# A change to a kernel

A Trainium2 kernel in Tile. Each change is traced through the code before it is run; then its result is given, and at the end why.

## The inputs

The reference program's inputs, by name, type and shape:

~~~text
x: float32 [2, 1024, 256]
cond_2048: float32 [2, 512]
cond_1024: float32 [2, 256]
mask_BxS_ik0: int32 [2, 1024]
mask_BxS_ff1: float32 [2, 1024]
L0_cond_ln_g: float32 [256]
L0_cond_ln_b: float32 [256]
L0_cond_ada_w: float32 [768, 512]
L0_cond_ada_b: float32 [768]
L0_cond_in_proj_w: float32 [1024, 256]
L0_cond_conv_w: float32 [512, 4]
L0_cond_conv_b: float32 [512]
L0_cond_x_proj_w: float32 [96, 512]
L0_cond_dt_proj_w: float32 [512, 64]
L0_cond_dt_proj_b: float32 [512]
L0_cond_A_log: float32 [512, 16]
L0_cond_D_param: float32 [512]
L0_cond_out_proj_w: float32 [256, 512]
L1_cond_norm1_g: float32 [256]
L1_cond_norm1_b: float32 [256]
L1_cond_norm2_g: float32 [256]
L1_cond_norm2_b: float32 [256]
L1_cond_Wx: float32 [512, 256]
L1_cond_bx: float32 [512]
L1_cond_Wz: float32 [512, 256]
L1_cond_bz: float32 [512]
L1_cond_Wf: float32 [256, 512]
L1_cond_bf: float32 [256]
L1_cond_Wada: float32 [768, 512]
L1_cond_bada: float32 [768]
L1_cond_Wc1: float32 [512, 512]
L1_cond_bc1: float32 [512]
L1_cond_Wc2: float32 [512, 512]
L1_cond_bc2: float32 [512]
L1_cond_Wdbc1: float32 [96, 512]
L1_cond_Wdt1: float32 [512, 64]
L1_cond_bdt1: float32 [512]
L1_cond_Alog1: float32 [512, 16]
L1_cond_Dp1: float32 [512]
L1_cond_Wdbc2: float32 [96, 512]
L1_cond_Wdt2: float32 [512, 64]
L1_cond_bdt2: float32 [512]
L1_cond_Alog2: float32 [512, 16]
L1_cond_Dp2: float32 [512]
L2_cond_norm_scale: float32 [256]
L2_cond_norm_bias: float32 [256]
L2_cond_Wq: float32 [256, 256]
L2_cond_bq: float32 [256]
L2_cond_Wk: float32 [256, 256]
L2_cond_bk: float32 [256]
L2_cond_Wv: float32 [256, 256]
L2_cond_bv: float32 [256]
L2_cond_film_emb_W: float32 [512, 512]
L2_cond_film_emb_b: float32 [512]
L2_cond_film_norm_scale: float32 [256]
L2_cond_film_norm_bias: float32 [256]
L2_cond_film_out_W: float32 [256, 256]
L2_cond_film_out_b: float32 [256]
L3_cond_norm_w: float32 [256]
L3_cond_norm_b: float32 [256]
L3_cond_q_w: float32 [256, 256]
L3_cond_q_b: float32 [256]
L3_cond_k_w: float32 [256, 256]
L3_cond_k_b: float32 [256]
L3_cond_v_w: float32 [256, 256]
L3_cond_v_b: float32 [256]
L3_cond_emb_w: float32 [512, 512]
L3_cond_emb_b: float32 [512]
L3_cond_sb_norm_w: float32 [256]
L3_cond_sb_norm_b: float32 [256]
L3_cond_out_w: float32 [256, 256]
L3_cond_out_b: float32 [256]
~~~

## The kernel

This version passes the check below. Parts that the changes do not touch are left out, as marked.

~~~python
from contextlib import ExitStack
import concourse.bass as bass
import concourse.tile as tile
from concourse import mybir
from concourse._compat import with_exitstack
from concourse.bass import ts
from concourse.bass_utils import run_bass_kernel_spmd
from concourse.masks import make_identity
F32 = mybir.dt.float32
I32 = mybir.dt.int32
AF = mybir.ActivationFunctionType
ALU = mybir.AluOpType
AX = mybir.AxisListType
B, T, D, DI, N, R = 2, 1024, 256, 512, 16, 64
H, DH = 16, 16
P = 128
NT = T // P
NS, DS = 4, 32
NK = N // NS
EPS = 1e-5
NEG = -1e30
RATES = (1750, 1750, 1000, 1100, 1250, 1250)
RATES3 = (640, 400)
_COLS = {}
_NCOLS = 0
for _name, _n in (
    ("ln_g0", 2), ("ln_b0", 2), ("ada_b0", 4), ("conv_w", 16), ("conv_b", 4),
    ("dt_b0", 4), ("D0", 4), ("Alog0", 64),
    ("n2g", 2), ("n2b", 2), ("bx", 4), ("bz", 4), ("bc1", 4), ("bc2", 4),
    ("dt_b1", 4), ("dt_b2", 4), ("D1", 4), ("D2", 4), ("Alog1", 64), ("Alog2", 64),
    ("ng2", 2), ("nb2", 2), ("bk2", 2), ("bv2", 2), ("emb_b2", 4), ("fg2", 2), ("fb2", 2),
    ("ng3", 2), ("nb3", 2), ("bq3", 4), ("bk3", 4), ("emb_b3", 4), ("fg3", 2), ("fb3", 2),
    ("mask3", 16),
):
    _COLS[_name] = (_NCOLS, _n)
    _NCOLS += _n
_ROWS = {n: i for i, n in enumerate(("bf1", "bq2", "bo2", "bv3", "bo3"))}
@with_exitstack
def kernel_body(ctx: ExitStack, tc: tile.TileContext, a: dict, out: bass.AP):
    nc = tc.nc
    const = ctx.enter_context(tc.tile_pool(name="const", bufs=1))
    wp = ctx.enter_context(tc.tile_pool(name="wp", bufs=1))
    act = ctx.enter_context(tc.tile_pool(name="act", bufs=15))
    hbp = ctx.enter_context(tc.tile_pool(name="hbp", bufs=8))
    small = ctx.enter_context(tc.tile_pool(name="small", bufs=2))
    dram = ctx.enter_context(tc.tile_pool(name="dram", bufs=1, space=bass.MemoryType.DRAM))
    home = [act]
    def abuf(shape=(P, T), dtype=F32, pool=None):
        return (pool or home[0]).tile(list(shape), dtype, tag="act", name="act_t")
    psum = []
    def wide():
        return psum[-1].tile([P, T], F32, tag="dA", name="dA_t", bufs=2)
    def bank(tag=None):
        tag = tag or mode["bank"]
        return psum[-1].tile([P, 512], F32, tag=tag, name=f"{tag}_t", bufs=banks[tag])
    banks = {"bank": 2, "ys": 2, "av": 1, "sc": 6}
    mode = {"bank": "bank", "part": False, "tail": False, "least": 640}
    def hb():
        return hbp.tile([P, T], F32, tag="hb", name="hb_t")
    def dbuf(shape, name):
        return dram.tile(list(shape), F32, tag=name, name=name)
    work, held = [0], [0]
    def mm(o, w, x, **kw):
        work[0] += x.shape[-1]
        nc.tensor.matmul(o, w, x, **kw)
    def flip(o, x):
        work[0] += P // 2
        nc.tensor.transpose(o, x, ident)
    delayed = []
    def later(slots, what):
        if mode["tail"]:
            what()
        else:
            delayed.append([slots, what])
    def flush(slots=None):
        for v in list(delayed):
            v[0] -= 1
            if slots is None or v[0] <= 0:
                delayed.remove(v)
                v[1]()
    def save(slots, to, t):
        later(slots, lambda: nc.sync.dma_start(to, t))
    cols = const.tile([P, _NCOLS], F32, tag="cols", name="cols")
    nc.sync.dma_start(cols, a["cols"])
    cT = const.tile([P, 4, B], F32, tag="cT", name="cT")
    nc.sync.dma_start(cT, a["condT"])
    mcol_i = const.tile([P, B * NT], I32, tag="mcol_i", name="mcol_i")
    nc.sync.dma_start(mcol_i, a["mask_i_cols"])
    ident = const.tile([P, P], F32, tag="ident", name="ident")
    make_identity(nc, ident)
    ones = const.tile([1, P], F32, tag="ones", name="ones")
    nc.gpsimd.memset(ones, 1.0)
    eps = const.tile([P, 1], F32, tag="eps", name="eps")
    nc.gpsimd.memset(eps, EPS)
    one = const.tile([P, 1], F32, tag="one", name="one")
    nc.gpsimd.memset(one, 1.0)
    blk = const.tile([P, P], F32, tag="blk", name="blk")
# ... lines 98 to 107 left out
    fold = const.tile([P, DS], F32, tag="fold", name="fold")
    nc.vector.tensor_reduce(fold, ident.rearrange("p (c n) -> p c n", n=NS), AX.X, ALU.add)
    keep = const.tile([P, B * NT], F32, tag="keep", name="keep")
    nc.vector.tensor_scalar(keep, mcol_i, 1.0, None, ALU.not_equal)
    def col(name, i=0, n=1):
        at, size = _COLS[name]
        assert i + n <= size
        return cols[:, at + i : at + i + n]
    def row(name):
        t = small.tile([P, D], F32, tag="row", name="row", bufs=1)
        nc.sync.dma_start(t, a["rows"][0, ts(_ROWS[name], D)].partition_broadcast(P))
        return t
    negA = []
    for i in range(3):
        t = const.tile([P, 64], F32, tag=f"negA{i}", name=f"negA{i}")
        nc.scalar.activation(t, col(f"Alog{i}", 0, 64), AF.Exp)
        nc.vector.tensor_scalar_mul(t, t, -1.0)
        negA.append(t)
    sc = const.tile([P, 4, B], F32, tag="sc", name="sc")
    nc.scalar.activation(sc, cT, AF.Silu)
    nc.scalar.preload_act_table_set("natural_log_exp_and_others")
    def small_t(shape, tag, bufs=2):
        return small.tile(list(shape), F32, tag=tag, name=tag, bufs=bufs)
    def load_k(name, width):
        tiles = []
        for k in range(4):
            t = abuf((P, width))
            nc.sync.dma_start(t, a[name][ts(k, P), :width])
            tiles.append(t)
        return tiles
    def cond_cols(w, bias, n, aff):
        o = const.tile([P, n, B], F32, tag=f"cc_{bias}", name=f"cc_{bias}")
        held[0] += 1
        ps = bank()
        for c in range(n):
            for k in range(4):
                mm(
                    ps[:, c * B : (c + 1) * B], w[k][:, ts(c, P)], sc[:, k, :],
                    start=(k == 0), stop=(k == 3),
                )
# ... lines 148 to 154 left out
    def cond_rows(w, scb, brow, at, b, name, res):
        def make():
            ps = bank()
            for k in range(4):
                mm(ps[:, :D], scb[:, k, b, :], w[k][:, at : at + D], start=(k == 0), stop=False)
            mm(ps[:, :D], ones, brow[:, at : at + D], start=False, stop=True)
            return ps
        def use(ps):
            o = const.tile([P, D], F32, tag=name, name=name)
            nc.scalar.copy(o, ps[:, :D])
            res.append(o)
        return make, use
    def affine(mod, scale_at, shift_at, g, bias, name):
        s = const.tile([P, 2, B], F32, tag=f"{name}s", name=f"{name}s")
        o = const.tile([P, 2, B], F32, tag=f"{name}o", name=f"{name}o")
        for c in range(2):
            nc.vector.tensor_scalar(
                s[:, c, :], mod[:, scale_at + c, :], 1.0, None, ALU.add
            )
            nc.vector.scalar_tensor_tensor(
                o[:, c, :], s[:, c, :], col(bias, c), mod[:, shift_at + c, :], ALU.mult, ALU.add
            )
            nc.vector.tensor_scalar(s[:, c, :], s[:, c, :], col(g, c), None, ALU.mult)
        return s, o
    def spread_cond():
        scb = abuf((P, 4, B, P))
        nc.scalar.copy(scb, sc.unsqueeze(3).to_broadcast([P, 4, B, P]))
        return scb
    cond = {"gate1": [], "s1": [], "o1": []}
    def cond_first():
        w = load_k("ada_w0", 2 * D)
        for _ in cond_cols(w, "ada_b0", 4, (2, 0, "ln_g0", "ln_b0", "aff0")):
            pass
        def gates():
            scb = spread_cond()
            brow, w = abuf((1, D)), abuf((P, 4, D))
            nc.sync.dma_start(brow, a["ada_row0"][:, 2 * D :])
            nc.sync.dma_start(
                w, a["ada_w0"][:, 2 * D :].rearrange("(k p) m -> p k m", p=P)
            )
# ... lines 195 to 203 left out
    def cond_later():
        scb = spread_cond()
        brow = abuf((1, 3 * D))
        nc.sync.dma_start(brow, a["ada_row1"])
        w = load_k("ada_w1", 3 * D)
        g1 = abuf((P, 2, D))
        nc.sync.dma_start(g1[:, 0, :], a["norm1_g"].partition_broadcast(P))
        nc.sync.dma_start(g1[:, 1, :], a["norm1_b"].partition_broadcast(P))
        yield 5 * T
        made = []
# ... lines 214 to 220 left out
        for b in range(B):
# ... lines 222 to 226 left out
            nc.gpsimd.tensor_tensor(s, s, g1[:, 0, :], ALU.mult)
            cond["s1"].append(s)
            cond["o1"].append(o)
            yield
    def cond_last():
        for i in (2, 3):
            w = load_k(f"emb_w{i}", 2 * D)
            yield 4 * T
            yield from cond_cols(
                w, f"emb_b{i}", 4, (0, 2, f"fg{i}", f"fb{i}", f"aff{i}")
            )
            yield
    def weight(name, k, width, at=0, k0=0, slots=0, tag=None):
        t = wp.tile(
            [P, k, width], F32, tag=tag or f"w{k * width}", name=f"w_{name}",
            bufs=4 if tag is None and k * width == 1024 else 1,
        )
        src = a[name].rearrange("(k p) m -> p k m", p=P)[:, k0 : k0 + k, at : at + width]
        if slots:
            save(slots, t, src)
        else:
            nc.sync.dma_start(t, src)
        return t
    def weight64(name, slots=0):
        t = wp.tile([R, DI], F32, tag="dt", name=f"w_{name}")
        if slots:
            save(slots, t, a[name])
        else:
            nc.sync.dma_start(t, a[name])
        return t
    def positions(src, i):
        return src[ts(i, 512), :].rearrange("(t p) d -> p t d", p=P)
    def pipe(*pairs):
        waiting = []
        for make, use in pairs:
            if len(waiting) == banks["bank"]:
                last = waiting.pop(0)
                last[0](last[1])
                held[0] -= 1
                if mode["part"]:
                    yield
            waiting.append((use, make()))
            held[0] += 1
            yield
        for use, ps in waiting:
            use(ps)
            held[0] -= 1
            yield
    def stats(src, mv):
        for j in range(4):
            st = small_t((P, 6), "st", 4)
            nc.vector.bn_stats(st, src[:, j, :])
            nc.vector.bn_aggr(mv[:, j, :], st)
    def root(mv):
        r = small_t((P, mv.shape[1]), "rstd", 4)
        nc.scalar.activation(r, mv[:, :, 1], AF.Ln, bias=eps)
        nc.scalar.activation(r, r, AF.Exp, scale=-0.5)
        return r
    def refine(mv, r):
        q = small_t((P, mv.shape[1]), "newt", 4)
        nc.vector.scalar_tensor_tensor(q, mv[:, :, 1], EPS, r, ALU.add, ALU.mult)
        nc.vector.tensor_tensor(q, q, r, ALU.mult)
        nc.vector.tensor_scalar(q, q, -0.5, 1.5, ALU.mult, ALU.add)
        nc.vector.tensor_tensor(r, r, q, ALU.mult)
        nc.vector.scalar_tensor_tensor(q, mv[:, :, 0], -1.0, r, ALU.mult, ALU.mult)
        return q
    def scaled(src, r, q):
        o = abuf((P, 4, D))
        for j in range(4):
            nc.scalar.activation(
                o[:, j, :], src[:, j, :], AF.Identity,
                bias=q[:, j : j + 1], scale=r[:, j : j + 1],
            )
        return o
    def normed(src, res):
        mv = small_t((P, 4 * len(src), 2), "mv", 4)
        for i, t in enumerate(src):
            stats(t, mv[:, ts(i, 4), :])
            yield
        r = root(mv)
        yield mode["least"] * 3 // 2
        q = refine(mv, r)
        yield
        for i, t in enumerate(src):
            res.append(scaled(t, r[:, ts(i, 4)], q[:, ts(i, 4)]))
            yield
    def silu(t):
        nc.scalar.activation(t, t, AF.Silu)
        nc.scalar.preload_act_table_set("natural_log_exp_and_others")
    def channels(src, dst, func, scale, bias, halves=(0, 1)):
        def turn(i, c):
            ps = bank()
            for j in range(4):
                flip(ps[:, ts(j, P)], src[halves.index(i)][:, j, ts(c, P)])
            return ps
        def take(i, c, ps):
            nc.scalar.activation(
                dst[c][:, ts(i, 512)], ps, AF.Identity, bias=bias(c), scale=scale(c)
            )
# ... lines 326 to 334 left out
    def project(w, src, m, ch, ps=None):
        ps = bank() if ps is None else ps
        n = len(src)
        for k in range(n):
            mm(
                ps, w[k // 2][:, k % 2, ts(m, P)], src[k][:, ts(ch, 512)],
                start=(k == 0), stop=(k == n - 1),
            )
        return ps
    def projected(w, src, func, bias, res, keep=True, to=None, count=None):
        def take(m, ch, ps):
            if ch == 0:
                res.append(abuf())
            kw = {} if bias is None else {"bias": bias(m)}
            nc.scalar.activation(res[-1][:, ts(ch, 512)], ps, AF.Identity, **kw)
        def leave(m):
            if func is AF.Silu:
                silu(res[-1])
            if to is not None:
                save(2, to[ts(m, P), :], res[-1])
            if not keep:
                res.pop()
            if count is not None:
                later(2, lambda: count.append(m))
        def ended(m, ch, ps):
            take(m, ch, ps)
            held[0] -= 1
            if ch == 1:
                if func is AF.Silu:
                    yield
                leave(m)
                yield
        waiting = []
        for m in range(4):
            for ch in range(2):
                if len(waiting) == banks["bank"]:
                    yield from ended(*waiting.pop(0))
                waiting.append((m, ch, project(w, src, m, ch)))
                held[0] += 1
                yield
        for v in waiting:
            yield from ended(*v)
    def by_position(w, src, t2, bias=None):
        ps = bank().rearrange("p (t d) -> p t d", t=2)
        n = len(src)
        for i in range(2):
            for k in range(n):
                mm(
                    ps[:, i, :], src[k][:, ts(2 * t2 + i, P)], w[:, k, :],
                    start=(k == 0), stop=(bias is None and k == n - 1),
                )
            if bias is not None:
                mm(ps[:, i, :], ones, bias[0:1, :], start=False, stop=True)
        return ps
    def twice(v, n=2):
        return v.unsqueeze(1).to_broadcast([P, n, D])
    def diag(v, name=None, out=None):
        t = small_t((P, P), name) if out is None else out
        nc.scalar.activation(t, ident, AF.Identity, scale=v)
        return t
    def ssm_inputs(key, u, w_xp, w_dt, dt_b, st):
        dbl = abuf((R + 2 * N, T))
        def low(ch):
            ps = bank()
            for k in range(4):
                mm(
                    ps[: R + 2 * N, :], w_xp[:, k, :], u[k][:, ts(ch, 512)],
                    start=(k == 0), stop=(k == 3),
                )
            return ps
        def take(ch, ps):
            nc.scalar.copy(dbl[:, ts(ch, 512)], ps[: R + 2 * N, :])
# ... lines 407 to 423 left out
        def high(d, ch):
            held[0] += 1
            ps = bank()
            mm(ps, w_dt[:, ts(d, P)], dbl[:R, ts(ch, 512)], start=True, stop=True)
            return ps
        def parts(d, ch, ps, dt, dtu):
            held[0] -= 1
            nc.scalar.activation(dt[:, ts(ch, 512)], ps, AF.Abs, bias=col(dt_b, d))
            if key == "00" and d == 0:
                nc.vector.tensor_scalar(
                    dtu[:, ts(ch, 512)], ps, col(dt_b, d), 0.0, ALU.add, ALU.max
                )
            else:
                nc.scalar.activation(dtu[:, ts(ch, 512)], ps, AF.Relu, bias=col(dt_b, d))
        def both(d, o, x, y, op):
            if key == "00" and d == 0:
                nc.vector.tensor_tensor(o[:, :512], x[:, :512], y[:, :512], op)
                nc.gpsimd.tensor_tensor(o[:, 512:], x[:, 512:], y[:, 512:], op)
            else:
                nc.gpsimd.tensor_tensor(o, x, y, op)
# ... lines 444 to 466 left out
    def layer0(b, st):
# ... lines 468 to 486 left out
        def smooth(m):
            nc.scalar.activation(u[m], u[m], AF.Silu)
            save(2, st["u"][ts(m, P), :], u[m])
# ... lines 490 to 508 left out
        for m in range(4 if b else 0):
# ... lines 510 to 512 left out
            def conv(ch):
                ps = bank()
                for j in range(4):
                    lag = j if ch == 0 else 0
                    mm(
                        ps[:, lag:], dg[3 - j], xin[:, 512 * ch + lag - j : 512 * ch + 512 - j],
                        start=(j == 0), stop=(j == 3),
                    )
                return ps
            def shifted(ch, ps):
                nc.scalar.activation(t[:, ts(ch, 512)], ps, AF.Identity, bias=col("conv_b", m))
# ... lines 524 to 530 left out
            save(2, st["u"][ts(m, P), :], t)
            u.append(t)
        yield from ssm_inputs(f"0{b}", u, w_xp, w_dt, "dt_b0", st)
        yield from projected(
            w_in[1:], xn, AF.Silu, None, [], False, st["g"], st["gates"]
        )
    def layer1(b, st1, st2):
        mz = []
        xn = []
        def way(i):
            return [weight(f"c{i}_w", 2, DI, 0, k) for k in (0, 2)]
        def one_way(i, st, wz):
            w_xp, w_dt = weight(f"xp_w{i}", 4, R + 2 * N, slots=2), weight64(f"dt_w{i}", 2)
            st["u"] = dbuf((DI, T), f"u{i}{b}")
            z = []
            yield from projected(
                wz, mz, AF.Identity, lambda m: col(f"bc{i}", m), z, True, st["u"]
            )
            yield from ssm_inputs(f"{i}{b}", z, w_xp, w_dt, f"dt_b{i}", st)
        def first():
            xt = yield from halves_of(x_of[1][b])
            w_z, w_x = [[weight("xz_w", 2, DI, at)] for at in (DI, 0)]
            st1["x"] = dbuf((T, D), f"x1{b}")
            skip = []
            yield from normed(xt, skip)
            for v in skip:
                nc.vector.tensor_tensor(v, v, twice(cond["s1"][b], 4), ALU.mult)
                nc.gpsimd.tensor_tensor(v, v, twice(cond["o1"][b], 4), ALU.add)
                yield
            o = []
            yield from normed(skip, o)
            for i, v in enumerate(skip):
                nc.gpsimd.tensor_tensor(v, v, twice(cond["gate1"][b], 4), ALU.mult)
                nc.gpsimd.tensor_tensor(xt[i], xt[i], v, ALU.add)
                save(3, positions(st1["x"], i), xt[i])
                yield
            xn.extend(abuf() for _ in range(2))
            yield from channels(
                o, xn, AF.Identity, lambda c: col("n2g", c), lambda c: col("n2b", c)
            )
            yield from projected(
                w_z, xn, AF.Identity, lambda m: col("bz", m), mz
            )
            wz1 = way(1)
            st2["g"] = dbuf((DI, T), f"g1{b}")
            yield from projected(
                w_x, xn, AF.Silu, lambda m: col("bx", m), [], False, st2["g"], st2["gates"]
            )
            wz2.append(way(2))
            yield from one_way(1, st1, wz1)
        def second():
            yield from one_way(2, st2, wz2[0])
        wz2 = []
        return first(), second()
    def load_src(src, bias, halves=(0, 1)):
        far = bias is not None and mode["tail"]
        xt = [abuf((P, 4, D)) for _ in halves]
        for i, t in zip(halves, xt):
            nc.sync.dma_start(t, positions(src, i))
            if far:
                nc.gpsimd.tensor_tensor(t, t, twice(bias, 4), ALU.add)
        return xt, None if far else bias
    def residual(y, w, xt, bias, dst, t2s=range(NT // 2)):
        def use(t2, ps):
            xr = xt[(t2 - t2s[0]) // 2][:, ts(t2 % 2, 2), :]
            nc.vector.tensor_tensor(xr, xr, ps, ALU.add)
            if dst is not None:
                save(2, dst[ts(t2, 2 * P), :].rearrange("(t p) d -> p t d", p=P), xr)
        return pipe(*(
            (lambda t2=t2: by_position(w, y, t2, bias), lambda ps, t2=t2: use(t2, ps))
            for t2 in t2s
        ))
    x_of = {n: [[] for _ in range(B)] for n in (1, 2, 3)}
    class Behind:
        def __init__(self):
            self.queue = []
            self.soon = []
            self.credit = 0
        def add(self, *steps):
            self.queue.extend(steps)
        def first(self, steps, slots):
            self.soon.append([slots, steps])
        def step(self):
            while self.queue or self.soon:
                if self.soon and self.soon[0][0] <= 0 and (held[0] == 0 or not self.queue):
                    self.queue.insert(0, self.soon.pop(0)[1])
                if not self.queue:
                    return 0
                at = work[0]
                try:
                    least = next(self.queue[0])
                    return max(work[0] - at, least or mode["least"])
                except StopIteration:
                    self.queue.pop(0)
            return 0
        def slot(self, columns):
            flush(1)
            for v in self.soon:
                v[0] -= 1
            self.credit = min(self.credit + columns, 2 * T)
            while (self.queue or self.soon) and self.credit > 0:
                cost = self.step()
                if not cost:
                    break
                self.credit -= cost
        def until(self, done):
            while not done():
                if delayed:
                    flush()
                    continue
                for v in self.soon:
                    v[0] = 0
                assert self.queue or self.soon
                self.step()
    behind = Behind()
    class Scan:
        def __init__(self, key, nA, Dp, rev, gate, add=None):
            self.st = {"key": key, "have": [], "gates": []}
            self.nA, self.Dp, self.rev, self.gate, self.add = nA, Dp, rev, gate, add
            self.bc = [[None] * NK, [None] * NK]
            self.sp, self.ys, self.rest = {}, {}, {}
        def load_bc(self, k):
            for w in range(2):
                t = bcp.tile([P, T], F32, tag="bc", name="bc")
                at = w * N + k * NS
                nc.sync.dma_start(
                    t,
                    self.st["bc"][at : at + NS, :].unsqueeze(0).to_broadcast([DS, NS, T]),
                )
                self.bc[w][k] = t
        def load_spread(self, c, w):
            behind.until(lambda: len(self.st["have"]) > c // 4)
            t = spread.tile([P, T], F32, tag=f"sp{w}", name=f"sp{w}")
            nc.sync.dma_start(
                t,
                self.st["dt"][w, c * DS : (c + 1) * DS, :]
                .unsqueeze(1).to_broadcast([DS, NS, T]),
            )
            self.sp[c, w] = t
        def load_rest(self, d):
            srcs = {"u": self.st["u"]}
            if self.add is not None:
                srcs["y"] = self.add.st["y"]
            self.rest[d] = {"D": diag(col(self.Dp, d), "dgD")}
            for key, src in srcs.items():
                t = fin.tile([P, T], F32, tag=f"f{key}", name=f"f{key}")
                nc.sync.dma_start(t, src[ts(d, P), :])
                self.rest[d][key] = t
        def halves(self, dram_t, d, cp):
            return [dram_t[d * P + 64 * cp : d * P + 64 * cp + 64, ts(ch, 512)] for ch in range(2)]
        def load_gate(self, d, cp):
            if self.gate:
                behind.until(lambda: len(self.st["gates"]) > d)
                t = fin.tile([P, 512], F32, tag="fg", name="fg")
                for ch, src in enumerate(self.halves(self.st["g"], d, cp)):
                    nc.sync.dma_start(t[ts(ch, 64), :], src)
                self.rest[d]["g"] = t
        def decay(self, c, k):
            dA = wide()
            at = c * NK + k
            nc.scalar.activation(dA, self.sp[c, 0], AF.Exp, scale=self.nA[:, at : at + 1])
            return dA
        def inputs(self, c, k):
            e = hb()
            nc.gpsimd.tensor_tensor(e, self.sp[c, 1], self.bc[0][k], ALU.mult)
            return e
        def tile(self, c, k, dA, e):
            far = k % 2 == 1 and c % 2 == 0
            h = e if far else dA
            if self.rev:
                nc.vector.tensor_tensor_scan(
                    h[:, ::-1], dA[:, ::-1], e[:, ::-1], 0.0, ALU.mult, ALU.add
                )
            else:
                nc.vector.tensor_tensor_scan(h, dA, e, 0.0, ALU.mult, ALU.add)
            if far:
                return lambda: nc.gpsimd.tensor_tensor(e, h, self.bc[1][k], ALU.mult)
            nc.vector.tensor_tensor(e, h, self.bc[1][k], ALU.mult)
        def begin(self, d, cp):
            self.ys[d, cp] = bank("ys")
            rest = self.rest[d]
            r = ts(cp, 64)
            for ch in range(2):
                o = self.ys[d, cp][ts(ch, 64), :]
                nc.tensor.matmul(
                    o, rest["D"][r, r], rest["u"][r, ts(ch, 512)], start=True, stop=False
                )
                if self.add is not None:
                    nc.tensor.matmul(
                        o, ident[r, r], rest["y"][r, ts(ch, 512)], start=False, stop=False
                    )
        def fold(self, d, cp, k, es):
            for ch in range(2):
                for j, e in enumerate(es):
                    at = 64 * ch + DS * j
                    nc.tensor.matmul(
                        self.ys[d, cp][at : at + DS, :], fold, e[:, ts(ch, 512)],
                        start=False, stop=(k == NK - 1),
                    )
        def finish(self, d, cp):
            t = yp.tile([P, 512], F32, tag="y", name="y")
            if self.gate:
                nc.vector.tensor_tensor(t, self.ys[d, cp], self.rest[d]["g"], ALU.mult)
            else:
                nc.scalar.copy(t, self.ys[d, cp])
            if "y" not in self.st:
                self.st["y"] = dbuf((DI, T), f"y_{self.st['key']}")
            for ch, dst in enumerate(self.halves(self.st["y"], d, cp)):
                save(1, dst, t[ts(ch, 64), :])
    def chain(scans, rates, early, mid, after):
        pairs = [
            (i, d, cp, k)
            for i in range(len(scans)) for d in range(4) for cp in range(2) for k in range(NK)
        ]
        made = {"decay": {}, "inputs": {}}
        def ahead(n, kind):
            if n < 2 * len(pairs):
                i, d, cp, k = pairs[n // 2]
                made[kind][n] = getattr(scans[i], kind)(4 * d + 2 * cp + n % 2, k)
        def fold(p):
            i, d, cp, k = pairs[p]
            if k == 0:
                scans[i].begin(d, cp)
            scans[i].fold(d, cp, k, [made["inputs"].pop(2 * p + j) for j in range(2)])
        def following(p):
            q = p - pairs[p][3] + NK
            if q < len(pairs):
                i, d, cp, _ = pairs[q]
                return scans[i], 4 * d + 2 * cp
# ... lines 760 to 773 left out
        for p, (i, d, cp, k) in enumerate(pairs):
# ... lines 775 to 794 left out
            ended = pairs[p - 3][:3] if p > 2 and k == 2 else None
            if ended and not scans[ended[0]].gate:
                scans[ended[0]].finish(*ended[1:])
            rest = s.tile(4 * d + 2 * cp, k, made["decay"].pop(2 * p), made["inputs"][2 * p])
# ... lines 799 to 805 left out
            ahead(2 * p + 2, "decay")
            if k == 2 and nxt:
                nxt[0].load_spread(nxt[1] + 1, 0)
            ahead(2 * p + 4, "inputs")
            if rest:
                rest()
            if k == 1 and nxt:
                nxt[0].load_spread(nxt[1] + 1, 1)
            behind.slot(rates[i])
            s.tile(4 * d + 2 * cp + 1, k, made["decay"].pop(2 * p + 1), made["inputs"][2 * p + 1])
            if final and i + 1 < len(scans):
                scans[i + 1].load_bc(k)
        fold(len(pairs) - 1)
        scans[-1].finish(3, 1)
        flush()
    def stylize(b, y, aff, w_o, bias, src, dst, halves=(0, 1), to=None):
# ... lines 822 to 832 left out
        )
        if to is not None:
            to.extend(xt)
    def halves_of(there):
        while not there:
            yield 2 * T
        return list(there)
    def normed_channels(there, g, bias, xn, then=lambda: None):
        xb = yield from halves_of(there)
        o = []
        yield from normed(xb, o)
        then()
        xn.extend(abuf() for _ in range(2))
        yield from channels(o, xn, AF.Identity, lambda c: col(g, c), lambda c: col(bias, c))
    def layer2(b, src, dst):
        w_qk, w_vo = [weight("w2", 2, 2 * D, 2 * i * D) for i in range(2)]
        w_k = [w_qk[:, :, D:]]
        mneg_i, mneg = abuf((P, T), I32), abuf()
        nc.sync.dma_start(mneg_i, a["mask_i"][b].partition_broadcast(P))
        xn = []
        yield from normed_channels(x_of[2][b], "ng2", "nb2", xn)
        nc.vector.tensor_scalar(mneg, mneg_i, 1.0, NEG, ALU.is_equal, ALU.mult)
        kp = [abuf((P, 4, D)) for _ in range(2)]
        for c in range(2):
            kT = abuf()
            def masked(ch, ps):
                nc.vector.scalar_tensor_tensor(
                    kT[:, ts(ch, 512)], ps, col("bk2", c), mneg[:, ts(ch, 512)],
                    ALU.add, ALU.add,
                )
# ... lines 863 to 866 left out
            mx = small_t((P, 1), "kmx")
            nc.vector.tensor_reduce(mx, kT, AX.X, ALU.max, negate=True)
            yield
            sm = small_t((P, 1), "ksm")
# ... lines 871 to 877 left out
            def turned(i):
                ps = bank()
                for j in range(4):
                    flip(ps[:, ts(j, P)], kT[:, ts(4 * i + j, P)])
                return ps
            def put(i, ps):
                nc.scalar.copy(kp[i][:, :, ts(c, P)], ps.rearrange("p (t d) -> p t d", t=4))
# ... lines 885 to 888 left out
        def kept(t2, ps):
            for i in range(2):
                t = 2 * t2 + i
                nc.vector.tensor_scalar(
                    vp[t // 4][:, t % 4, :], ps[:, i, :],
                    keep[:, b * NT + t : b * NT + t + 1], None, ALU.mult,
                )
        yield from pipe(*(
            (lambda t2=t2: by_position(w_vo[:, :, 0:D], xn, t2),
             lambda ps, t2=t2: kept(t2, ps))
            for t2 in range(NT // 2)
        ))
        r_bq2 = row("bq2")
        qT = [abuf() for _ in range(2)]
        rq = small.tile([P, NT, H], F32, tag="rq", name="rq", bufs=1)
        for t2 in range(NT // 2):
            ps = by_position(w_qk[:, :, 0:D], xn, t2)
            held[0] += 1
            yield
            pv = ps.rearrange("p t (h e) -> p (t h) e", e=DH)
            mx = small_t((P, 2 * H), "qmx")
            nc.vector.tensor_tensor(ps, ps, twice(r_bq2), ALU.add)
            nc.vector.tensor_reduce(mx, pv, AX.X, ALU.max)
            q = small_t((P, 2, D), "t2", 1)
            qv = q.rearrange("p t (h e) -> p (t h) e", e=DH)
            nc.vector.tensor_tensor(
                qv, pv, mx.unsqueeze(2).to_broadcast([P, 2 * H, DH]), ALU.subtract
            )
            held[0] -= 1
            yield
            nc.scalar.activation(q, q, AF.Exp)
            yield mode["least"] * 3 // 2
            ps = bank()
            for c in range(2):
                for i in range(2):
                    flip(ps[:, ts(2 * c + i, P)], q[:, i, ts(c, P)])
            rv = rq[:, ts(t2, 2), :].rearrange("p t h -> p (t h)")
            held[0] += 1
            nc.vector.tensor_reduce(rv, qv, AX.X, ALU.add)
            nc.vector.reciprocal(rv, rv)
            yield
            for c in range(2):
                nc.scalar.copy(qT[c][:, ts(t2, 256)], ps[:, ts(c, 256)])
            held[0] -= 1
            yield
        at = small.tile([P, 2, P], F32, tag="at", name="at", bufs=1)
        def inner(c):
            ps = bank()
            for t in range(NT):
                mm(
                    ps[:, :P], vp[t // 4][:, t % 4, ts(c, P)], kp[t // 4][:, t % 4, ts(c, P)],
                    start=(t == 0), stop=(t == NT - 1),
                )
            return ps
        yield from pipe(*(
            (lambda c=c: inner(c),
# ... lines 945 to 950 left out
        def outer(t2):
            ps = bank()
            for i in range(2):
                for c in range(2):
                    mm(
                        ps[:, ts(2 * i + c, P)], qT[c][:, ts(2 * t2 + i, P)], at[:, c, :],
                        start=True, stop=True,
                    )
            return ps
        def divided(t2, ps):
            nc.vector.tensor_tensor(
                y[t2 // 2][:, ts(t2 % 2, 2), :].rearrange("p t (h e) -> p (t h) e", e=DH),
                ps.rearrange("p (h e) -> p h e", e=DH),
                rq[:, ts(t2, 2), :].rearrange("p t h -> p (t h)").unsqueeze(2)
                .to_broadcast([P, 2 * H, DH]),
                ALU.mult,
            )
# ... lines 968 to 972 left out
    def layer3(b, st):
# ... lines 974 to 978 left out
        def zeros():
            for _ in range(NT // 2):
                v = abuf((P, 2, H, 32))
                nc.gpsimd.memset(v, 0.0)
                nc.gpsimd.memset(v[:, :, :, DH : DH + 1], 1.0)
                vs.append(v)
        yield from normed_channels(x_of[3][b], "ng3", "nb3", xn, zeros)
        mrow = abuf((4, T))
        nc.sync.dma_start(mrow, a["mask_f"][b].partition_broadcast(4))
        def masked(t2, ps):
            nc.vector.tensor_tensor(ps, ps, twice(r_bv3), ALU.add)
            for i in range(2):
                nc.scalar.activation(
                    vs[t2][:, i, :, 0:DH], ps[:, i, :].rearrange("p (h e) -> p h e", e=DH),
                    AF.Identity, scale=col("mask3", b * NT + 2 * t2 + i),
                )
            st["v"].append(vs[t2])
        yield from pipe(*(
            (lambda t2=t2: by_position(w_v, xn, t2),
             lambda ps, t2=t2: masked(t2, ps))
            for t2 in range(NT // 2)
        ))
        nc.vector.tensor_scalar(mrow, mrow, 1.0, 1e6, ALU.subtract, ALU.mult)
        for g in range(4):
            qa, ka = [abuf(pool=act if b else None) for _ in range(2)]
            def put(o, ch, bias, ps):
                nc.scalar.activation(o[:, ts(ch, 512)], ps, AF.Identity, bias=bias)
            yield from pipe(
                *((lambda ch=ch: project(w_q, xn, g, ch),
                   lambda ps, ch=ch: put(qa, ch, col("bq3", g), ps)) for ch in range(2)),
                *((lambda ch=ch: project(w_k, xn, g, ch),
                   lambda ps, ch=ch: put(ka, ch, col("bk3", g), ps)) for ch in range(2)),
            )
            save(2, ka[DH + 1 :: 32, :], mrow)
            later(2, lambda v=(qa, ka): st["qk"].append(v))
            yield
    def last(b, st, src, i):
        w_o = weight("vo_w3", 2, D, D)
        y = [abuf((P, 4, D))]
        def turn(t):
            ps = bank()
            for g in range(4):
                flip(ps[:, ts(g, P)], st["y"][g][:, ts(t, P)])
            return ps
        def divide(t, ps):
            pv = ps.rearrange("p (h e) -> p h e", e=32)
            rs = small_t((P, H, 1), "rs")
            nc.vector.reciprocal(rs, pv[:, :, DH : DH + 1])
            nc.vector.tensor_tensor(
                y[0][:, t % 4, :].rearrange("p (h e) -> p h e", e=DH),
                pv[:, :, 0:DH], rs.to_broadcast([P, H, DH]), ALU.mult,
            )
        yield from pipe(*(
            (lambda t=t: turn(t), lambda ps, t=t: divide(t, ps))
            for t in range(4 * i, 4 * i + 4)
        ))
        yield from stylize(b, y, "aff3", w_o, row("bo3"), src, out[b], (i,))
    def attention(sts, done):
        groups = [(b, g) for b in range(B) for g in range(4)]
        mx, mh = {}, {}
        def qk(n):
            b, g = groups[n]
            behind.until(lambda: len(sts[b]["qk"]) > g)
            return sts[b]["qk"][g]
        def score(n, step, j, top):
            qa, ka = qk(n)
            r = slice(32 * j, 32 * j + 32)
            at, wide_at = divmod(step, 2) if top else divmod(step, NT)[::-1]
            w, x = (qa, ka) if top else (ka, qa)
            ps = bank("sc")
            nc.tensor.matmul(
                ps, w[r, ts(at, P)], x[r, ts(wide_at, 512)], start=True, stop=True
            )
            return ps
        def top(n, step, j, ps):
            t, ch = divmod(step, 2)
            if n not in mh:
                mh[n] = small.tile([P, NT, 2, 4], F32, tag="mh", name="mh", bufs=2)
            nc.vector.tensor_reduce(mh[n][:, t, ch, j : j + 1], ps, AX.X, ALU.max)
        def maxima(n, half):
            h = slice(4 * half, 4 * half + 4)
            nc.vector.tensor_tensor(
                tops.rearrange("p t (j i) -> p t j i", i=32)[:, :, :, DH],
                mh[n][:, h, 0, :], mh[n][:, h, 1, :], ALU.max,
            )
            yield
            ps = bank("sc")
            for t in range(4):
                flip(ps[:, ts(t, P)], tops[:, t, :])
            yield
            qa = qk(n)[0]
            nc.vector.tensor_tensor(
                qa[:, ts(half, 512)], qa[:, ts(half, 512)], ps, ALU.subtract
# ... lines 1072 to 1074 left out
        nc.gpsimd.memset(tops, 0.0)
        def sums(part, n, step, es):
            b, g = groups[n]
            ch, t = divmod(step, NT)
            if t == 0 and part == 0:
                sums.av = bank("av")
            for j in range(4):
                at = (j % 2) * 512 + part * 256
                nc.tensor.matmul(
                    sums.av[32 * j : 32 * j + 32, ts(part, 256)],
                    sts[b]["v"][t // 2][:, t % 2, 4 * g + j, :], es[j // 2][:, at : at + 256],
                    start=(t == 0 and part == 0), stop=(t == NT - 1 and part == 1),
                )
            if t == NT - 1 and part == 1:
                if ch == 0:
                    sts[b]["y"].append(abuf())
                nc.vector.tensor_copy(sts[b]["y"][-1][:, ts(ch, 512)], sums.av)
        late = None
        half1 = None
        for n in range(-1, len(groups)):
            has_e, has_m = n >= 0, n + 1 < len(groups)
            rate = RATES3[max(n, 0) // 4]
            half0 = None
            for step in range(2 * NT):
                if half1 is not None:
                    next(half1)
                if step == 9 and has_m:
                    half0 = maxima(n + 1, 0)
                if half0 is not None and step < 12:
                    next(half0)
                es = [hb() for _ in range(2)] if has_e else None
                for part in range(2):
                    e = [2 * part, 2 * part + 1]
                    m = [2 - 2 * part, 3 - 2 * part]
                    if not has_m:
                        e, m = (range(4), []) if part == 0 else ([], [])
                    if not has_e:
                        e, m = ([], range(4)) if part == 0 else ([], [])
                    made = []
                    for i in range(4):
                        for js, kind in ((e, False), (m, True)):
                            if i < len(js):
                                ps = score(n + 1 if kind else n, step, js[i], kind)
                                made.append((kind, js[i], ps))
                    for kind, j, ps in made:
                        if kind:
                            top(n + 1, step, j, ps)
                        else:
                            nc.scalar.activation(
                                es[j // 2][:, ts(j % 2, 512)], ps, AF.Exp
                            )
                    if late is not None:
                        sums(part, *late)
                        if part == 1 and late[0] % 4 == 3 and late[1] == NT - 1:
                            done(late[0] // 4, 0)
                        if part == 1:
                            late = None
                    behind.slot(rate)
                if has_e:
                    late = (n, step, es)
                if step == 2:
                    half1 = None
            if has_m:
                half1 = maxima(n + 1, 1)
            if n in (3, 7):
                for part in range(2):
                    sums(part, *late)
                late = None
                done(n // 4, 1)
        mode.update(bank="sc", part=False)
        while behind.queue or behind.soon:
            behind.slot(2 * T)
    x2 = [dbuf((T, D), f"x2{b}") for b in range(B)]
    x3 = [dbuf((T, D), f"x3{b}") for b in range(B)]
    ctx.enter_context(tc.manual_schedule())
    sts = [{"v": [], "qk": [], "y": []} for _ in range(B)]
    with ExitStack() as s:
        bcp, spread, fin, yp = [
            s.enter_context(tc.tile_pool(name=n, bufs=k))
            for n, k in (("bcp", 8), ("spread", 3), ("fin", 1), ("yp", 2))
        ]
        psum.append(s.enter_context(tc.tile_pool(name="psS", bufs=1, space=bass.MemoryType.PSUM)))
        s00 = Scan("00", negA[0], "D0", False, True)
        s01 = Scan("01", negA[0], "D0", False, True)
        s10 = Scan("10", negA[1], "D1", False, False)
        s20 = Scan("20", negA[2], "D2", True, True, s10)
        s11 = Scan("11", negA[1], "D1", False, False)
        s21 = Scan("21", negA[2], "D2", True, True, s11)
        p00, p01 = layer0(0, s00.st), layer0(1, s01.st)
        p10, p20 = layer1(0, s10.st, s20.st)
        p11, p21 = layer1(1, s11.st, s21.st)
        class Closing:
            def __init__(self, name, gate, b, st, src, dst, n, bias=None):
                self.name, self.gate, self.b, self.st = name, gate, b, st
                self.src, self.dst, self.n, self.bias = src, dst, n, bias
            def early(self):
                gate = cond[self.gate][self.b]
                self.w = weight(self.name, 4, D, tag="wout")
                self.row = self.bias and row(self.bias)
                nc.gpsimd.tensor_tensor(self.w, self.w, twice(gate, 4), ALU.mult)
                if self.bias:
                    nc.gpsimd.tensor_tensor(self.row, self.row, gate, ALU.mult)
            def mid(self):
                self.y = [abuf() for _ in range(4)]
                for d in range(3):
                    nc.sync.dma_start(self.y[d], self.st["y"][ts(d, P), :])
                self.res = load_src(self.src(), self.row)
            def after(self):
                there = []
                def load():
                    nc.sync.dma_start(self.y[3], self.st["y"][3 * P :, :])
                    there.append(1)
                def steps():
                    while not there:
                        yield 2 * T
                    yield from residual(self.y, self.w, *self.res, self.dst)
                    x_of[self.n][self.b].extend(self.res[0])
                later(3, load)
                behind.first(steps(), 5)
        outs = [
            Closing("out_w0", "gate0", b, s0.st, lambda b=b: a["x"][b], None, 1)
            for b, s0 in enumerate((s00, s01))
        ] + [
            Closing("f_w", "gate1", b, s2.st, lambda s1=s1: s1.st["x"], x2[b], 2, "bf1")
            for b, (s1, s2) in enumerate(((s10, s20), (s11, s21)))
        ]
        behind.add(p00)
        for _ in range(7):
            behind.step()
        behind.add(
            cond_first(), cond_later(), p01, p10, p20, cond_last(), p11, p21,
            layer2(0, x2[0], x3[0]), layer3(0, sts[0]),
        )
        chain(
            [s00, s01, s10, s20, s11, s21],
            RATES,
            *zip(*[*(
                (o.early, o.mid, o.after) if o else (lambda: None,) * 3
                for o in (outs[0], outs[1], None, outs[2], None)
            ), (outs[3].early, lambda: None, lambda: None)]),
        )
        behind.until(lambda: len(sts[0]["qk"]) == 4)
    home[0] = ctx.enter_context(tc.tile_pool(name="act2", bufs=17))
    psum.append(ctx.enter_context(tc.tile_pool(name="psA", bufs=1, space=bass.MemoryType.PSUM)))
    banks["bank"] = 1
    mode.update(part=True, tail=True, least=320)
    outs[3].mid()
    outs[3].after()
    def done(b, half):
        behind.add(last(b, sts[b], x3[b], half))
    behind.add(layer2(1, x2[1], x3[1]), layer3(1, sts[1]))
    attention(sts, done)
def _layout(i):
    import numpy as np
    f = {k: np.asarray(v) for k, v in i.items()}
    def cols(v):
        return v.reshape(-1, P).T
    def cols2(v):
        return v.reshape(-1, P, v.shape[1]).transpose(1, 0, 2).reshape(P, -1)
    def states(v):
        o = v.reshape(DI // DS, DS, NK, NS).transpose(1, 3, 0, 2)
        return o.reshape(P, -1)
    def heads(v, const_at=None):
        o = np.zeros((*v.shape[:-1], H, 32), v.dtype)
        o[..., :DH] = v.reshape(*v.shape[:-1], H, DH)
        if const_at is not None:
            o[..., const_at] = 1.0
        return o.reshape(*v.shape[:-1], H * 32)
# ... lines 1243 to 1293 left out
def kernel(**inputs):
    import concourse.bacc as bacc
    nc = bacc.Bacc("TRN2", target_bir_lowering=False, num_devices=1)
    arrays = _layout(inputs)
    aps = {
        k: nc.dram_tensor(f"in_{k}", v.shape, mybir.dt.from_np(v.dtype), kind="ExternalInput").ap()
        for k, v in arrays.items()
    }
    out = nc.dram_tensor("out", (B, T, D), F32, kind="ExternalOutput").ap()
# ... lines 1303 to 1307 left out
~~~

## The check

Each version is built for the chip and then run in the instruction-level simulator with its race detector on. The run must end, and the outputs must be finite and agree with the reference within bounds. A version can fail by a data race, a semaphore race, a deadlock, NaN or inf, wrong values, a read of memory that it has not written, or a refusal by the build. The simulator fills memory that was never written with NaN and refuses most reads of bytes that still belong to an earlier tile. Tile gives a tile its slot at its first write; tiles of one tag take their slots in the order in which the code first writes them, while other ready work may be reordered; a deadlock over slots is found when the kernel is built. The race detector takes semaphore waits and drains, with what follows from them, as order. Queue order serves between TensorE's matmuls and transposes, except in the row-tile case below; on another engine it does not order a compute instruction's write after an earlier compute instruction's read, whatever the distance. It also counts as data races, when nothing orders them, two engines on one PSUM bank and 32-partition quadrant, reads included; two matmuls from different row tiles of one tiling mode into one bank and quadrant; and two Pool instructions in which different Q7 cores both read or both write the same 16 partitions, the cores being counted from each operand's start partition. A wait on an engine's compute instruction covers its earlier compute instructions. Most reads of SBUF or PSUM bytes last written under another tensor's name are refused, padding included.

## Change 1, to the kernel above

~~~diff
--- before.py
+++ after.py
@@ -20,7 +20,6 @@
 EPS = 1e-5
 NEG = -1e30
 RATES = (1750, 1750, 1000, 1100, 1250, 1250)
-RATES3 = (640, 400)
 _COLS = {}
 _NCOLS = 0
 for _name, _n in (
@@ -54,7 +53,7 @@
         tag = tag or mode["bank"]
         return psum[-1].tile([P, 512], F32, tag=tag, name=f"{tag}_t", bufs=banks[tag])
     banks = {"bank": 2, "ys": 2, "av": 1, "sc": 6}
-    mode = {"bank": "bank", "part": False, "tail": False, "least": 640}
+    mode = {"bank": "bank", "tail": False, "least": 640}
     def hb():
         return hbp.tile([P, T], F32, tag="hb", name="hb_t")
     def dbuf(shape, name):
@@ -257,14 +256,17 @@
     def positions(src, i):
         return src[ts(i, 512), :].rearrange("(t p) d -> p t d", p=P)
     def pipe(*pairs):
+        if mode["tail"]:
+            for make, use in pairs:
+                use(make())
+                yield
+            return
         waiting = []
         for make, use in pairs:
             if len(waiting) == banks["bank"]:
                 last = waiting.pop(0)
                 last[0](last[1])
                 held[0] -= 1
-                if mode["part"]:
-                    yield
             waiting.append((use, make()))
             held[0] += 1
             yield
@@ -627,6 +629,10 @@
             flush(1)
             for v in self.soon:
                 v[0] -= 1
+            if mode["tail"]:
+                for _ in range(columns):
+                    self.step()
+                return
             self.credit = min(self.credit + columns, 2 * T)
             while (self.queue or self.soon) and self.credit > 0:
                 cost = self.step()
@@ -904,7 +910,8 @@
         for t2 in range(NT // 2):
             ps = by_position(w_qk[:, :, 0:D], xn, t2)
             held[0] += 1
-            yield
+            if not mode["tail"]:
+                yield
             pv = ps.rearrange("p t (h e) -> p (t h) e", e=DH)
             mx = small_t((P, 2 * H), "qmx")
             nc.vector.tensor_tensor(ps, ps, twice(r_bq2), ALU.add)
@@ -926,7 +933,8 @@
             held[0] += 1
             nc.vector.tensor_reduce(rv, qv, AX.X, ALU.add)
             nc.vector.reciprocal(rv, rv)
-            yield
+            if not mode["tail"]:
+                yield
             for c in range(2):
                 nc.scalar.copy(qT[c][:, ts(t2, 256)], ps[:, ts(c, 256)])
             held[0] -= 1
@@ -1093,7 +1101,6 @@
         half1 = None
         for n in range(-1, len(groups)):
             has_e, has_m = n >= 0, n + 1 < len(groups)
-            rate = RATES3[max(n, 0) // 4]
             half0 = None
             for step in range(2 * NT):
                 if half1 is not None:
@@ -1129,7 +1136,7 @@
                             done(late[0] // 4, 0)
                         if part == 1:
                             late = None
-                    behind.slot(rate)
+                    behind.slot(1)
                 if has_e:
                     late = (n, step, es)
                 if step == 2:
@@ -1141,9 +1148,9 @@
                     sums(part, *late)
                 late = None
                 done(n // 4, 1)
-        mode.update(bank="sc", part=False)
+        mode["bank"] = "sc"
         while behind.queue or behind.soon:
-            behind.slot(2 * T)
+            behind.slot(1)
     x2 = [dbuf((T, D), f"x2{b}") for b in range(B)]
     x3 = [dbuf((T, D), f"x3{b}") for b in range(B)]
     ctx.enter_context(tc.manual_schedule())
@@ -1167,6 +1174,7 @@
             def __init__(self, name, gate, b, st, src, dst, n, bias=None):
                 self.name, self.gate, self.b, self.st = name, gate, b, st
                 self.src, self.dst, self.n, self.bias = src, dst, n, bias
+                self.last = n == 2 and b == 1
             def early(self):
                 gate = cond[self.gate][self.b]
                 self.w = weight(self.name, 4, D, tag="wout")
@@ -1175,14 +1183,21 @@
                 if self.bias:
                     nc.gpsimd.tensor_tensor(self.row, self.row, gate, ALU.mult)
             def mid(self):
-                self.y = [abuf() for _ in range(4)]
+                self.y = [abuf() for _ in range(3)]
                 for d in range(3):
                     nc.sync.dma_start(self.y[d], self.st["y"][ts(d, P), :])
+                if not self.last:
+                    self.rest()
+            def rest(self):
+                self.y.append(abuf())
+                if self.last:
+                    nc.sync.dma_start(self.y[3], self.st["y"][3 * P :, :])
                 self.res = load_src(self.src(), self.row)
             def after(self):
                 there = []
                 def load():
-                    nc.sync.dma_start(self.y[3], self.st["y"][3 * P :, :])
+                    if not self.last:
+                        nc.sync.dma_start(self.y[3], self.st["y"][3 * P :, :])
                     there.append(1)
                 def steps():
                     while not there:
@@ -1190,7 +1205,7 @@
                     yield from residual(self.y, self.w, *self.res, self.dst)
                     x_of[self.n][self.b].extend(self.res[0])
                 later(3, load)
-                behind.first(steps(), 5)
+                behind.first(steps(), 7 if self.last else 5)
         outs = [
             Closing("out_w0", "gate0", b, s0.st, lambda b=b: a["x"][b], None, 1)
             for b, s0 in enumerate((s00, s01))
@@ -1211,14 +1226,14 @@
             *zip(*[*(
                 (o.early, o.mid, o.after) if o else (lambda: None,) * 3
                 for o in (outs[0], outs[1], None, outs[2], None)
-            ), (outs[3].early, lambda: None, lambda: None)]),
+            ), (outs[3].early, outs[3].mid, lambda: None)]),
         )
         behind.until(lambda: len(sts[0]["qk"]) == 4)
     home[0] = ctx.enter_context(tc.tile_pool(name="act2", bufs=17))
     psum.append(ctx.enter_context(tc.tile_pool(name="psA", bufs=1, space=bass.MemoryType.PSUM)))
     banks["bank"] = 1
-    mode.update(part=True, tail=True, least=320)
-    outs[3].mid()
+    mode["tail"] = True
+    outs[3].rest()
     outs[3].after()
     def done(b, half):
         behind.add(last(b, sts[b], x3[b], half))
~~~

### Trace

1. Hunks in order.
 - `RATES3` goes, and `"part"` leaves `mode`.
 - `pipe` in the tail becomes make-then-use, one pair at a time (PSUM tag `bank`, later `sc`).
 - `slot` in the tail runs `step()` `columns` times.
 - `layer2` loses two yields in the tail (tag `bank`, `held`).
 - `attention` calls `slot(1)`, and its drain loop does too.
 - `Closing` splits: `mid` takes three `act` tiles; `rest` takes the fourth and `load_src`. For the last Closing, `rest` loads `y[3]` and `after` does not. The soon delay is 7.
 - `chain` receives `outs[3].mid` as its sixth `mid`. After the chain, `outs[3].rest()` replaces `mid()`, and `least` stays 640.

2. Tail `pipe`, with `banks["bank"] = 1`. Could a bank be rewritten before its use is issued? For pair 0, `make()` takes the bank, the matmuls write it and `use` reads it; only then does pair 1 ask for the bank. One slot rotates and Tile supplies the waits. `held` is no longer raised there, so `soon` may be inserted between pairs, but no bank is pending at that yield. This closes.

3. The `layer2` yields. After `by_position`, the vector reads of `ps` are issued without a break. Then `held` drops, the code yields, and the second `bank()` follows after the exp. The second removed yield sits between `reciprocal` and the copies of the same `ps`. No read moves ahead of its writer.

4. `slot(1)` in the tail: `range(1)` gives one `step()` per slot, with 32 slots per group `n`. In the final loop the queue drains one step at a time until empty, and `soon` has long been inserted. The loop ends.

5. `y[3]`. For the last Closing, `rest` reads `st["y"][3P:]` after `chain` has returned. The chain ends with `scans[-1].finish(3, 1)` and `flush()`, so those saves are already issued and Tile orders the DRAM read behind them. `after()` runs with `tail` True, so `later` executes `load` at once; `there` fills and `steps` proceeds. `load_src` takes the tail path, so the `gpsimd` add uses `self.row`, which `early` built. This closes.

6. `mid` inside the chain. Which pool serves it? `abuf()` uses `home[0]`, which is `act` (15 slots) until the line `home[0] = ... act2` after the chain. Before the change all four `y` tiles of `outs[3]` came from `act2`. Now three come from `act`, first written by the DMAs in `mid`. Their only readers are the `by_position` matmuls of `residual`, issued in the tail after `outs[3].after()`. They therefore hold three `act` slots across `behind.until(lambda: len(sts[0]["qk"]) == 4)`.

7. What else must sit in `act` at that `until`? In `layer3(0)` the printed allocations are:
 - `vs`: 4 tiles, read by `sums` in attention;
 - `xn`: 2 tiles, read by `project` up to group 3;
 - `mrow`: 1 tile, read by the save of group 3;
 - `qa, ka`: 8 tiles. For `b = 0`, `pool=None` gives `home[0]`, hence `act`. All are kept in `st["qk"]` and read by `score` in attention.
 Together 4 + 2 + 1 + 8 = 15, which is the whole pool. With three `y` tiles that is 18.

8. Does the order save it? If `layer3(0)` had already ended when `mid` runs, `xn` and `mrow` would be free, and 12 + 3 = 15 fits. So the question is whether group 3 is issued before `mid`. The call line of `mid` in `chain` is left out. The printed end of `chain` (fold, finish, flush) contains no `mid`, so the sixth one falls within the loop, during the last scan if the lists follow the scan index.

9. Credit available. `layer2(0)` waits on `x_of[2][0]`, filled by the residual of `outs[2]`, whose y is scan 3's output. That cannot finish before scan 4. Scans 4 and 5 grant 64 × 1250 = 80000 columns each, so at most 160000 plus the 2048 carry, even at the very end. From this the residual itself takes 4 × 2048 plus two uses of 640, about 9500. What remains of `p11`/`p21` precedes `layer2(0)` in the queue as well. The `until` calls inside the chain stop once `s21`'s `have` and `gates` suffice, so they do not push `layer2(0)` along.

10. Cost of `layer2(0)`, at least 640 per yield.
 - `normed`: 1280 + 960 + 640 + 1280 = 4160; `channels` makes: about 2560.
 - The two key columns: about 4000 each at the least.
 - The v pipe: 4 × 1024 + 1280 = 5376.
 - The q loop: 4 × (1024 + 640 + 960 + 640 + 640) = 15616.
 - `inner`: 3328; `outer`: at least 2560.
 That is about 41600 without `stylize` (partly left out; it contains at least a residual).

11. Cost of `layer3(0)` up to the last `ka`: 4160 + 2560 + 5376, then three groups of 4 × 1024 + 1280 + 640 = 6016, then about 5000. This is about 35000. With step 10 and the 9500 it comes to about 86000 before `stylize`, against 162000 at most, from which what remains of `p11`/`p21` also comes off. So `mid` is likely, though not shown by this count, issued before group 3's `ka`, and the post-chain `until` does the remainder.

12. Follow it with slots. `y` holds 3, `vs` 4, `xn` 2 and `mrow` 1, which makes 10. Groups 0 and 1 bring it to 14 and `qa` of group 2 to 15. The `nc.scalar.activation` that first writes `ka` of group 2 has no slot. `xn` and `mrow` still have readers in group 3; `vs`, `qa` and `ka` wait for attention.

13. Could the `y` tiles be released first by reordering? Their readers are residual matmuls writing a `bank` of `psA`, a pool opened after `psS` closed. The code is also under `tc.manual_schedule()`, with those matmuls behind the group 2 and 3 projections on TensorE. Group 3's `project` needs a `bank` that rotates only through the blocked `put` calls, and `tc.manual_schedule()` keeps ScalarE in order too. The `y` release waits on work behind the blocked write, and that write waits on the `y` release. This is a cycle over slots.

14. Remaining places: the later `layer3(1)` tiles also use `act`, with the new pacing deciding when; this comes after the cycle and need not be settled. No operand of the change is new in engine or memory.

15. Weighing. `pipe`, `slot`, the `layer2` yields and the `y[3]` load close. The early `mid` pins three `act` slots while `layer3(0)` needs all fifteen, and `mid` likely comes first. The forecast is a slot deadlock found at the build; the doubt is the hidden call line of `mid` and the approximate costs.

Verdict before the run: it deadlocks (chance of passing: 22 in 100).

### Result

The version deadlocked.

~~~text
DeadlockException: Deadlock detected!
Tile act_t_9006 (needed by I-9011, InstActivation from kernel.py::1013) is waiting for a slot of tag 'act' of pool 'act' (bufs=15); all of that tag's slots are held by act_t_6294, act_t_6297, act_t_6300, act_t_6303, act_t_6588, act_t_6589, act_t_6664, act_t_6665, act_t_6890, act_t_8683, act_t_8684, act_t_8788, act_t_8789, act_t_8900, act_t_8901.
Tile bank_t_9028 (needed by I-9029, InstMatmult from kernel.py::64) is waiting for a slot of tag 'bank' of pool 'psA' (bufs=1); all of that tag's slots are held by bank_t_9008.
If the tiles on a line above must be live at the same time, raise bufs= for their tag or give some of them another tag.
  line 1318, in kernel: with tile.TileContext(nc) as tc:
~~~

## Trying a fix

The blocked write, line 1013, is `put` in `layer3`. Its bank, `bank_t_9028`'s blocker `bank_t_9008`, is in `psA`, so this is `layer3(1)`, whose `qa, ka` use `act` explicitly; steps 7 to 13 blamed `layer3(0)`, and step 14 set this aside. By numbering, the 15 holders are `vs` of batch 0 (6294 to 6303), its last two `qa, ka` pairs (6588, 6664), likely `tops` (6890), and batch 1's first three pairs: 4 + 4 + 1 + 6. `act_t_9006` starts the fourth pair while attention group 2 still has scores to issue. `behind.slot(1)` brought that pair forward. Pair `g` fits once groups below `g` have ended: 5 + 2(4 - g) + 2(g + 1) = 15. A wait before allocation supplies this without moving tiles into `act2`.

~~~diff
--- before.py
+++ after.py
@@ -1009,4 +1009,6 @@
         nc.vector.tensor_scalar(mrow, mrow, 1.0, 1e6, ALU.subtract, ALU.mult)
         for g in range(4):
+            while b and len(sts[0]["y"]) <= g:
+                yield 2 * T
             qa, ka = [abuf(pool=act if b else None) for _ in range(2)]
             def put(o, ch, bias, ps):
~~~

The append of `y[g]` comes in group `g`, after every score of group `g - 1`, so each pair finds two free slots. Attention first asks for pair 0 at n = 3 and for pair 3 at n = 6, so no `until` should spin. The wait holds no bank. The risk is later: `last(0, ...)` starts later, and `act2` then holds about 4 + 2 + 4 + 5 = 15 of 17, with `stylize` partly hidden. A pass is likely. Chance of passing: 77 in 100.

The patched version passed the check.

The run confirms that the wait in `layer3` suffices, with the split of `mid` and `rest` left as changed; it was not run on a chip. That `tops` sits in `act` remains a guess at a left-out line. The patch cures the fault for the check. It orders somewhat more than needed: `y[g]` comes halfway through group `g`, and pair 0 waits as well.

## Why change 1 failed

A first write needs a free slot of its tag, and a slot is freed only after the last use of its tile; the message shows the rule, and the check states that such a deadlock is found at the build. Before the change nothing in `layer3` enforced this for batch 1. The column credit of `RATES3` spaced its steps, so attention had read enough pairs first.

On a chip. The build stops while the instructions are being ordered, so no program exists and nothing reaches a chip.

The trace in hindsight. The outcome was reached by a wrong cause: three early `y` tiles against `layer3(0)`.

Step 12, "has no slot": batch 0's pairs got slots; batch 1's last `qa` did not.
Step 13, "This is a cycle over slots": the reported cycle contains batch-1 pairs and, likely, no `y`. The patched version passed with the early `mid` left in.
Step 14, "comes after the cycle and need not be settled": that place was the fault.
Step 9, "about 9500": with the bias matmuls, 4 × 2560 + 1280 = 11520.

Step 11's order rested on `chain`'s left-out lines and on the credit count of steps 9 to 11; the result speaks against it. Step 4 counted 32 slots per group but never set them against slot releases. Step 15, which lists `slot` among the parts that "close", is false for the same reason. By the printed yields and an estimate for the left-out ones, `stylize` among them, roughly a hundred steps precede that `qa`, while group 2 of batch 0 is read until slot 128.

To carry over. When a change replaces the pacing between interleaved step streams, count at each allocation the tiles of the shared tag that still have a use to come in any stream, for every batch, including the tail, and compare the count with `bufs`.
